# A change to a kernel

A Trainium2 kernel in raw Bass. Each change is traced through the code before it is run; then its result is given, and at the end why.

## The inputs

From the reference program:

~~~python
kernel_name = 'mk_gnn_resnorm_d4_gnn_r8_ae1fa6'
~~~

The reference program's inputs, by name, type and shape:

~~~text
x: float32 [12500, 16]
src: int32 [400000]
dst: int32 [400000]
edge_attr_16: float32 [400000, 16]
edge_type_230: int32 [400000]
edge_type_90: int32 [400000]
edge_weight: float32 [400000]
L0_gnn_W1: float32 [16, 128]
L0_gnn_b1: float32 [128]
L0_gnn_W2: float32 [128, 256]
L0_gnn_b2: float32 [256]
L0_gnn_root: float32 [16, 16]
L1_gnn_W1: float32 [32, 16]
L1_gnn_b1: float32 [32]
L1_gnn_W2: float32 [16, 32]
L1_gnn_b2: float32 [16]
L2_gnn_rel_weight: float32 [230, 16, 16]
L2_gnn_loop_weight: float32 [16, 16]
L2_gnn_rel_emb: float32 [230, 16]
L3_gnn_Ws: float32 [16, 16]
L3_gnn_Wa: float32 [1, 48]
L3_gnn_weight: float32 [30, 16, 16]
L3_gnn_w_comp: float32 [90, 30]
~~~

## The kernel

This version passes the check below. Parts that the changes do not touch are left out, as marked.

~~~python
from contextlib import ExitStack
import numpy as np
import concourse.bass as bass
from concourse import mybir
F32 = mybir.dt.float32
I32 = mybir.dt.int32
BF16 = mybir.dt.bfloat16
F16 = mybir.dt.float16
F32R = mybir.dt.float32r
ALU = mybir.AluOpType
ACT = mybir.ActivationFunctionType
AXX = mybir.AxisListType.X
P = 128
EVENTS = [
    "order_in", "order_psum", "order_known", "sort_counts_in", "sort_tri_in", "sort_tri_psum", "sort_starts",
    "pool_consts", "kb2_clear", "b2_vt", "zeroed", "w_staged", "split_done", "parts1", "parts2", "parts3", "parts4", "dst_used", "same_in", "b2_o",
    "wrel_psum", "wrel_sb", "wvec_psum", "wvec_sb", "tri_in", "tri_psum", "end_ready", "root_t", "root_vt", "root_o",
    "root_used", "cnt_sqrt_in", "cnt_sqrt", "deg_in", "deg_sqrt", "c1_v", "c1_t", "c1_vt", "c1_h", "c1_relu", "c1_o",
    "c1_used", "lp_v", "lp_t", "lp_vt", "lp_o", "lp_used", "log_in", "log_sqrt", "log_rat", "log_ln", "lp_n2",
    "lp_tanh", "agg_n2", "agg_n",
] + ["ln_in", "ln_out"] \
  + ["tab", "strad_in", "strad_out", "strad_used", "out_ready"]
def build_gnn(nc, x, src, dst, attr, type230, type90, weight, w0a, b0a, w0b, b0b, root0,
              w1a, b1a, w1b, b1b, relw, loopw, relemb, Ws, Wa, bases, comp, out):
    N, C = x.shape
    E = src.shape[0]
    HID = w0a.shape[1]
    CC = C * C
# ... lines 29 to 32 left out
    TILES = E // P
    CH = 25
    NCH = TILES // CH
    S = 5
    IT = NCH // S
    assert CH * NCH == TILES and S * IT == NCH
    NQ, NJ = 125, 100
    assert NQ * NJ == N
    PAIRS = [(2 * j, min(2, CH - 2 * j)) for j in range((CH + 1) // 2)]
    NPR = len(PAIRS)
    QUADS = [(4 * i, min(4, CH - 4 * i)) for i in range((CH + 3) // 4)]
    NQD = len(QUADS)
    RH = R2 // 2
    assert 2 * RH == R2 and RH <= P
    NF = NJ * C
    BLK = [(8 * C * b, min(8 * C, NF - 8 * C * b)) for b in range((NF + 8 * C - 1) // (8 * C))]
    CW = [17, 16, 16, 17, 32]
    GW = [32, 16, 16, 16, 17]
    GA = [32, 16, 16, 17, 17]
    CI = [16, 0, 0, 17, 16]
    PK = [0, 12, 12, 5, 7]
    NPK = max(PK)
    def first_pick(l):
        return CH - PK[l]
    BK, JR = 5, NJ // 5
    JC = C * JR
    PW = [0, C, C, C, C + 1]
    PCOL = [(w * JR + 1) // 2 * 2 for w in PW]
    GRP = [(0, 3), (3, 3), (6, 3), (9, 3)]
    RGRP = [[], [], [], [(0, 3), (3, 2)], [(0, 2), (2, 2), (4, 2), (6, 1)]]
    NPG = [len(g) for g in RGRP]
    NGR = len(GRP)
    HALF = [(0, 12), (12, CH - 12)]
    NCOL = NPK
    PRIOR = [3, 3, 2, 2, 5]
    PICKED = [1, 2, 3, 4]
    RPK = max(PK[3:])
    assert max(n * PW[l] * JR for l in (3, 4) for _, n in RGRP[l]) <= 1600
    LOADS = [2, 2, 2, 1, 2]
    NAT = (CH + 7) // 8
    GROUPS = [[(slice(k, CH, 8), len(range(k, CH, 8))) for k in range(8)], None, None] + [
        [(slice(CH - PK[l] + t, CH - PK[l] + t + n), n) for t, n in RGRP[l]] + [(slice(t, t + n), n) for t, n in QUADS] for l in (3, 4)]
    BANKS = [[(2 * (k % 2), 2) for k in range(8)], None, None, [(0, 3), (4, 2)] + [(4 * (i % 2), 4) for i in range(6)] + [(3, 1)],
             [(4, 2), (6, 2), (0, 2), (2, 1)] + [((2 * i + 4) % 8, 2) for i in range(6)] + [(0, 1)]]
    MATS = [0, 3, 4]
    SB = [25, 25, 25, 25, 15]
    SP_BLOCKS = [[(r, min(SB[l], NJ - r)) for r in range(0, NJ, SB[l])] for l in range(5)]
    CURV, MIN_NORM, BALL_EPS, EPS, LN_EPS = 0.01, 1e-10, 1e-5, 1e-6, 1e-5
    SC = float(np.sqrt(CURV))
    BIG = 1e38
    MAGIC = 1.5 * 2 ** 23
    def mat_base(l):
        return sum(NCH * len(GROUPS[k]) for k in MATS if k < l)
    MFREE = 16
    FLIPS = [1, 3, 4]
    def flip_rounds(l):
        cols = NCOL * NCH if l == 1 else TILES
        blocks = [(P * b, min(P, cols - P * b)) for b in range((cols + P - 1) // P)]
        return [blocks[r:r + 16] for r in range(0, len(blocks), 16)]
    def flip_base(l):
        return sum(len(flip_rounds(k)) for k in FLIPS if k < l)
    def half_of(l, t):
        return int(l == 0 and t % 8 >= 4)
    def gathers(l, s):
        cols = [j for j in range(CH) if not first_pick(l) <= j < first_pick(l) + PK[l]]
        return [[j for j in cols if half_of(l, j) == h] for h in range(2)]
    def ga_base(l, h):
        return [16 * IT * sum(len(gathers(k, s)[h]) for k in range(l)) for s in range(S)]
    def hot_base(l):
        return NCH * (NGR * min(l - 1, 2) + max(l - 3, 0))
    def row_base(l):
        return 16 * IT * (min(l - 1, 2) + 2 * max(l - 3, 0))
    def ld_base(l):
        return 16 * IT * sum(LOADS[:l])
    with ExitStack() as ctx:
        def sb(name, shape, dt=F32):
            return ctx.enter_context(nc.sbuf_tensor(name, shape, dt))
        def sem(name):
            return ctx.enter_context(nc.semaphore(name))
        seg_dram = [nc.dram_tensor(f"running{l}", (E, CW[l]), F32, kind="Internal").ap() for l in range(5)]
        tab_dram = [nc.dram_tensor(f"table{l}", (N, GW[l]), F32, kind="Internal").ap() for l in range(5)]
        RECW = C + 5
        W_WGT, W_SRC, W_T2, W_T3, W_DST = range(C, C + 5)
        sorted_dram = nc.dram_tensor("sorted_edges", (E, RECW), F32, kind="Internal").ap()
        term_dram = nc.dram_tensor("edge_term", (E,), F32, kind="Internal").ap()
        code_dram = nc.dram_tensor("pick_codes", (NCH, NCOL * P), F16, kind="Internal").ap()
        type_dram = [nc.dram_tensor(f"edge_types{l}", (NCH, CH * P), BF16, kind="Internal").ap() for l in (3, 4)]
        cursor_dram = nc.dram_tensor("cursors", (N + P, 1), F32, kind="Internal").ap()
        wrel_dram = nc.dram_tensor("wrel", (C, R3, C), F32, kind="Internal").ap()
        PS = ctx.enter_context(nc.psum_tensor("PS", [P, 8, 512], F32))
        PSF = PS.rearrange("p b n -> p (b n)") if hasattr(PS, "rearrange") else PS[:].rearrange("p b n -> p (b n)")
        idx = sb("idx", [P, S, CH], I32)
        DIST = max(CH * P, BK * NPK * P // 2)
# ... lines 126 to 135 left out
        term = sb("term", [P, S, CH])
        ws8 = sb("ws8", [P, P])
        termw = sb("termw", [P, 8])
        wgt = sb("wgt", [P, S, CH])
        msg = sb("msg", [P, 3, CH * 32])
        acc = sb("acc", [P, 3, 32 * (CH + 1)])
        mask = sb("mask", [P, 3, 17 * (CH + 1)], BF16)
        same = sb("same", [P, TILES], BF16)
# ... lines 144 to 146 left out
        LOOP = late[:, 0:NF]
        Z = late[:, NF:2 * NF]
        ohq = wide[:, 3200:4800].bitcast(BF16)[:, 0:CH * NQ].rearrange("p (t q) -> p t q", q=NQ)
        atT = sb("atT", [P, 512])
        sml = sb("sml", [P, 12, CH])
        HALVES = [0, 0, 0, 2, 1]
        hot = sb("hot", [P, max(BK * NPK * P, max(HALVES[l] * CH * P + BK * PK[l] * P for l in (3, 4)))], F32R)
        poneh = hot[:, 0:BK * NPK * P].rearrange("p (m n) -> p m n", m=BK)
        def type_hots(l):
            return hot[:, 0:HALVES[l] * CH * P].rearrange("p (h n) -> p h n", h=HALVES[l])
        def pick_hots(l):
            c0 = HALVES[l] * CH * P
            return hot[:, c0:c0 + BK * PK[l] * P].rearrange("p (m n) -> p m n", m=BK)
# ... lines 160 to 174 left out
        iota_f = sb("iota_f", [P, P])
# ... lines 176 to 204 left out
        X = sb("X", [P, NF])
        BASE = sb("BASE", [P, NF])
        Y = sb("Y", [P, NF])
# ... lines 208 to 230 left out
        loaded = [sem(f"loaded{s}") for s in range(S)]
        att_in = [sem(f"att_in{s}") for s in range(S)]
        gathered = [[sem(f"gathered{h}_{s}") for s in range(S)] for h in range(2)]
        stored = [sem(f"stored{s}") for s in range(S)]
        chunks_done = sem("chunks_done")
        masked = sem("masked")
        scanned = sem("scanned")
        term_ready = sem("term_ready")
        term_st = [sem(f"term_st{s}") for s in range(S)]
        pool_chunks = sem("pool_chunks")
        node_rows = sem("node_rows")
        at_psum, at_sb = sem("at_psum"), sem("at_sb")
        h_psum, h_sb = sem("h_psum"), sem("h_sb")
        mats, mats_free = sem("mats"), sem("mats_free")
# ... lines 245 to 261 left out
        ev = {n: sem("ev_" + n) for n in EVENTS}
        def e_view(a, k0):
            return a.rearrange("(p t) -> p t", p=P)[:, bass.ds(k0, CH)]
        def gatv(s, l):
            return (gat if l else gat0)[:, s, 0:CH * GA[l]].rearrange("p (t c) -> p t c", c=GA[l])
        def matv(l, j, n):
            K, b = CI[l], BANKS[l][j][0]
            if j < NPG[l]:
                return PS[:, b:b + n, 0:PW[l] * JR].rearrange("p t (c r) -> p t c r", r=JR)
            if l == 3:
                return PS[:, b:b + n, 0:C * K].rearrange("p t (o i) -> p t o i", i=K)
            return PSF[:, 512 * b:512 * b + n * CC].rearrange("p (t o i) -> p t o i", t=n, i=K)
        HOME = [0, 1, 0, 1, 2]
        def msgv(s, l):
            return msg[:, HOME[s], 0:CH * CW[l]].rearrange("p (t c) -> p t c", c=CW[l])
        def accv(s, l):
            return acc[:, HOME[s], 0:CW[l] * (CH + 1)].rearrange("p (c t) -> p t c", t=CH + 1)
        def maskv(s):
            return mask[:, HOME[s], :].rearrange("p (c t) -> p c t", t=CH + 1)
        def nodes(a, w=C):
            return a.rearrange("p (r c) -> p r c", c=w)
        def bc_c(a, w=C):
            return a.unsqueeze(2).to_broadcast([a.shape[0], a.shape[1], w])
        def bc_r(a, n):
            return a.unsqueeze(1).to_broadcast([a.shape[0], n, a.shape[1]])
        iota_ps = PS[:, 7, P:2 * P]
        iota_jr = PS[:, 7, 512 - JR:512]
        block = ctx.enter_context(nc.Block())
        n_w = [0]
        @block.sync
        def _(sp):
            def load_dst(of):
                for to, frm in ((big2[:, 0:TILES].bitcast(I32), of), (nxt[0:P - 1, :], of[1:P, 0:1]),
                                (nxt[P - 1:P, :], of[P - 1:P, TILES - 1:TILES])):
                    sp.dma_start(to, frm, allow_slow_non_contiguous=True).then_inc(dld, 16)
# ... lines 297 to 305 left out
            def w(to, of):
                sp.dma_start(to, of, allow_slow_non_contiguous=True).then_inc(wld, 16)
                n_w[0] += 1
# ... lines 309 to 314 left out
            with sp.If(resort):
# ... lines 316 to 320 left out
                for sweep in range(2):
                    sp.wait_ge(ev["sort_counts_in" if sweep == 0 else "sort_starts"], 1)
                    sp.dma_start(cursor_dram[0:N].rearrange("(q r) a -> q (r a)", q=NQ), cnt[0:NQ, :]).then_inc(cur_set, 16)
                    with sp.Fori(0, TILES) as t:
                        sp.wait_ge(tile_free, t + (TILES * sweep + 1))
                        sp.sem_inc(sp_steps, 1)
                        sp.dma_start(recd[:, :], dstt[:, bass.ds(t, 1)], allow_slow_non_contiguous=True).then_inc(dst_in[sweep], 16)
                        if sweep:
                            for i, (to, a) in enumerate(pieces):
# ... lines 330 to 338 left out
            def load(l, it, s):
                k0 = it * (S * CH) + CH * s
                sp.wait_ge(chunks_done, it * S + (NCH * l + s + 1))
                sp.sem_inc(sp_steps, 1)
                edge_words = [(idx, src, W_SRC)]
                if l <= 2:
                    edge_words.append((wgt, weight, W_WGT))
                with sp.If(resort):
                    of = rect[:, bass.ds(k0, CH), :]
                    for to, _, k in edge_words:
                        o = of[:, :, k:k + 1]
                        sp.dma_start(to[:, s, :].unsqueeze(2), o if to is wgt else o.bitcast(I32),
                                     allow_slow_non_contiguous=True).then_inc(loaded[s], 16)
                with sp.Else():
                    for to, a, _ in edge_words:
                        sp.dma_start(to[:, s, :], e_view(a, k0)).then_inc(loaded[s], 16)
                if l == 4:
                    sp.dma_start(term[:, s, :], e_view(term_dram, k0)).then_inc(loaded[s], 16)
            def attributes(it, s):
                k0 = it * (S * CH) + CH * s
                to = att[:, s, :].rearrange("p (t c) -> p t c", c=C)
                with sp.If(resort):
                    sp.dma_start(to, rect[:, bass.ds(k0, CH), 0:C]).then_inc(att_in[s], 16)
                with sp.Else():
                    sp.dma_start(to, attr.rearrange("(p t) c -> p t c", p=P)[:, bass.ds(k0, CH), :]).then_inc(att_in[s], 16)
            def store(l, it, s):
                k0 = it * (S * CH) + CH * s
                if l == 0:
                    sp.wait_ge(term_ready, it * S + (s + 2))
                    sp.dma_start(e_view(term_dram, k0), term[:, s, :]).then_inc(term_st[s], 16)
                sp.wait_ge(chunks_done, it * S + (NCH * l + s + 1 + S))
                sp.dma_start(seg_dram[l].rearrange("(p t) c -> p t c", p=P)[:, bass.ds(k0, CH), :],
                             msgv(s, l)).then_inc(stored[s], 16)
            LAG = 3
            def spread_rows(l, it, s):
                sp.wait_ge(rows_used, it * S + ((l - 1) * NCH + s + 1 + S - PRIOR[s]))
                if l >= 3:
                    c0, w = (NPK - PK[l]) * P, PK[l] * P
                    sp.dma_start(rcodes[:, HOME[s], 0:w],
                                 code_dram[bass.ds(it * S + s, 1), c0:c0 + w].rearrange("a n -> (a n)").partition_broadcast(P)
                                 ).then_inc(rows_in[s], 16)
                n = NCOL * P if l <= 2 else CH * P
                of = code_dram if l <= 2 else type_dram[l - 3]
                sp.dma_start((rows_h if l <= 2 else rows_b)[:, HOME[s], 0:n],
                             of[bass.ds(it * S + s, 1), :].rearrange("a n -> (a n)").partition_broadcast(P)
                             ).then_inc(rows_in[s], 16)
            def flip(l):
                y = FLIPS.index(l)
                a, k = {1: (src, W_SRC), 3: (type230, W_T2), 4: (type90, W_T3)}[l]
                with sp.If(resort):
                    sp.dma_start(words, rect[:, :, k].bitcast(I32), allow_slow_non_contiguous=True).then_inc(sld, 16)
                with sp.Else():
                    sp.dma_start(words, a.rearrange("(p t) -> p t", p=P)).then_inc(sld, 16)
                sp.wait_ge(flip_sb, flip_base(l) + len(flip_rounds(l)))
                to = (code_dram if l == 1 else type_dram[l - 3]).rearrange("k (t p) -> (k t) p", p=P)
                of = (flip_h if l == 1 else flip_b)
                rows = NCOL * NCH if l == 1 else TILES
                b = rows // P
                sp.dma_start(to[0:b * P].rearrange("(b r) p -> r b p", r=P),
                             of[:, 0:b * P].rearrange("r (b p) -> r b p", p=P)).then_inc(flip_st, 16)
                sp.dma_start(to[b * P:rows], of[0:rows - b * P, b * P:b * P + P]).then_inc(flip_st, 16)
                sp.wait_ge(flip_st, 32 * y + 32)
            def table(i, of):
                sp.wait_ge(ev["tab"], i + 1)
                sp.dma_start(tab_dram[i].rearrange("(q r) c -> q (r c)", q=NQ), of).then_inc(tab_st, 16)
# ... lines 404 to 543 left out
        def _(pe):
            def transposes(of, ready):
                for b, (c0, n) in enumerate(BLK):
                    last = pe.transpose(PS[0:n, 4 + b // 4, (b % 4) * P:(b % 4) * P + NQ],
                                        of[0:NQ, c0:c0 + n], ident[0:NQ, 0:NQ])
                last.then_inc(ready, 1)
            def node_product(kron, done, of=VT):
                for b, (c0, n) in enumerate(BLK):
                    last = pe.matmul(PSF[0:NQ, c0:c0 + n], of[0:n, b, :], kron[0:n, 0:n], start=True, stop=True)
                last.then_inc(done, 1)
            def straddle(l):
                pe.wait_ge(ev["strad_in"], l + 1)
                for b, (r0, n) in enumerate(SP_BLOCKS[l]):
                    last = pe.matmul(PS[0:NQ, b, 0:n * CW[l]], ohqL[:, :], big2[:, r0 * CW[l]:(r0 + n) * CW[l]],
                                     start=True, stop=True)
                last.then_inc(ev["strad_out"], 1)
# ... lines 560 to 594 left out
            def mats_wait(l, m, it, j):
                n, (b, w) = len(BANKS[l]), BANKS[l][j]
                ago = next(d for d in range(1, n + 1) if BANKS[l][j - d][0] < b + w and b < sum(BANKS[l][j - d]))
                pe.wait_ge(mats_free, it * (S * n) + (m + MFREE + j - ago + 1))
            NG0 = len(GROUPS[0])
            with pe.Fori(0, IT) as it:
                def turn_attributes(s):
                    pe.wait_ge(att_in[s], it * 16 + 16)
                    for b in range(4):
                        n = min(8 * C, CH * C - 8 * C * b)
                        last = pe.transpose(PS[0:n, 6, b * P:b * P + P], att[:, s, 8 * C * b:8 * C * b + n], ident[:, :])
                    last.then_inc(at_psum, 1)
# ... lines 607 to 611 left out
                    def hidden(k):
                        n = P * GROUPS[0][k][1]
                        pe.matmul(PS[:, 4 + k % 2, 0:n], w0blk[:, k, :], atT[:, 0:n], start=True, stop=True).then_inc(h_psum, 1)
# ... lines 615 to 644 left out
            def flip(l):
                of, one = (flat_h, identh) if l == 1 else (flat_b, identb)
                pe.wait_ge(flat_ready, FLIPS.index(l) + 1)
                for r, blocks in enumerate(flip_rounds(l)):
                    if r:
                        pe.wait_ge(flip_sb, flip_base(l) + r)
                    for b, (c0, n) in enumerate(blocks):
                        last = pe.matmul(PS[0:n, 4 + b // 4, b % 4 * P:b % 4 * P + P], of[:, c0:c0 + n], one[:, :],
                                         start=True, stop=True)
                    last.then_inc(flip_psum, 1)
            def pick_pass(l):
                y = PICKED.index(l)
                pe.wait_ge(ev[f"parts{l}"], 1)
                with pe.Fori(0, IT) as it:
                    for s in range(S):
                        for i, (t0, n) in enumerate(GRP):
                            pe.wait_ge(poneh_ready, it * (S * NGR) + (NGR * (y * NCH + s) + i + 1))
                            back = i - 1 if i >= 2 else max(k for k in range(NGR) if k % 2 == i) + 1 - NGR
                            pe.wait_ge(picks_free, it * (S * NGR) + (NGR * (y * NCH + s) + NGR + back))
                            for u in range(n):
                                o = PS[:, 4 * (i % 2) + u, 0:JC]
# ... lines 666 to 702 left out
            def relation_pass(l):
                halves = 2 if l == 3 else 1
                K = RH if l == 3 else R3
# ... lines 706 to 711 left out
                with pe.Fori(0, IT) as it:
                    for s in range(S):
                        pe.wait_ge(poneh_ready, it * S + (hot_base(l) + s + 1))
                        for i, (t0, n) in enumerate(RGRP[l]):
                            mats_wait(l, c0 + ng * s, it, i)
                            for u in range(n):
                                o = PS[:, BANKS[l][i][0] + u, 0:pc]
# ... lines 719 to 724 left out
                        for i, (t0, n) in enumerate(QUADS):
                            for b, (h0, _) in enumerate(HALF):
                                if t0 == h0:
                                    pe.wait_ge(oneh_ready, it * (S * 2) + (o0 + 2 * s + b + 1))
                            mats_wait(l, c0 + ng * s, it, pg + i)
                            for u in range(n):
                                b = BANKS[l][pg + i][0]
# ... lines 732 to 744 left out
            straddle(4)
        @block.scalar
        def _(act):
            act.wait_ge(ev["w_staged"], 1)
            act.wait_ge(ev["zeroed"], 1)
            def run_mask(l, it, s):
                act.wait_ge(chunks_done, it * S + (NCH * l + s + S - 1))
                act.activation(maskv(s)[:, :, 1:CH + 1], bc_r(same[:, bass.ds(it * (S * CH) + CH * s, CH)], 17),
                               ACT.Identity).then_inc(masked, 1)
            act.wait_ge(ev["same_in"], 1)
            with act.Fori(0, IT) as it:
                for s in range(S):
                    act.wait_ge(at_psum, it * S + (s + 1))
                    act.copy(atT[:, 0:3 * P], PS[:, 6, 0:3 * P])
                    act.copy(atT[0:C, 3 * P:4 * P], PS[0:C, 6, 3 * P:4 * P]).then_inc(at_sb, 1)
                    run_mask(0, it, s)
                    for k, (_, n) in enumerate(GROUPS[0]):
                        act.wait_ge(h_psum, it * (S * len(GROUPS[0])) + (len(GROUPS[0]) * s + k + 1))
                        if k == 0:
                            act.wait_ge(term_st[s], it * 16 + 16)
                            act.copy(term[:, s, :], PS[:, 6, 0:CH]).then_inc(term_ready, 1)
                        act.activation(hsb[:, k % 2, 0:n * P], PS[:, 4 + k % 2, 0:n * P], ACT.Relu,
                                       bias=b0a_sb[:, 0:1]).then_inc(h_sb, 1)
            def root_of(wait, to, of, done, n=1):
                act.wait_ge(ev[wait], n)
                act.activation(to, of, ACT.Sqrt).then_inc(ev[done], 1)
            def flip(l):
                to = flip_h if l == 1 else flip_b
                for r, blocks in enumerate(flip_rounds(l)):
                    act.wait_ge(flip_psum, flip_base(l) + r + 1)
                    for b in range(0, len(blocks), 4):
                        c0, n = blocks[b][0], sum(k == P for _, k in blocks[b:b + 4]) * P
                        if n:
                            last = act.copy(to[:, c0:c0 + n], PS[:, 4 + b // 4, 0:n])
                    b, (c0, n) = len(blocks) - 1, blocks[-1]
                    if n < P:
                        last = act.copy(to[0:n, c0:c0 + P], PS[0:n, 4 + b // 4, b % 4 * P:b % 4 * P + P])
                    last.then_inc(flip_sb, 1)
            root_of("cnt_sqrt_in", na[0:NQ, 1, :], na[0:NQ, 0, :], "cnt_sqrt")
            flip(1)
            root_of("deg_in", na[0:NQ, 1, :], na[0:NQ, 0, :], "deg_sqrt")
            root_of("ln_in", na[0:NQ, 3, :], na[0:NQ, 2, :], "ln_out", 1)
            def pick_digits(l):
                y = PICKED.index(l)
                with act.Fori(0, IT) as it:
                    for s in range(S):
                        act.wait_ge(rows_in[s], it * 16 + (row_base(l) + 16))
                        code = rows_h[:, HOME[s], :]
                        for m in range(BK):
                            last = act.activation(pdist[:, m, :], code[:, 0:NPK * P], ACT.Abs, bias=negbank[:, m:m + 1])
                        last.then_inc(rows_used, 1)
                        act.drain()
                        for i, (t0, n) in enumerate(GRP):
                            act.wait_ge(picks, it * (S * NGR) + (NGR * (y * NCH + s) + i + 1))
                            c = slice(t0 * P, t0 * P + n * P)
                            act.activation(poneh[:, :, c], pdist[:, :, c], ACT.Relu, bias=ones_col[:, 0:1],
                                           scale=-1.0).then_inc(poneh_ready, 1)
                        run_mask(l, it, s)
                        act.drain()
            pick_digits(1)
            act.wait_ge(ev["c1_h"], 1)
            h1T = big2[:, 0:NJ // 4 * NQ].rearrange("p (q n) -> p q n", n=NQ)
            for b in range(7):
                n = min(4, NJ // 4 - 4 * b)
# ... lines 809 to 822 left out
            def norms(n):
                act.wait_ge(norm2, n)
                act.activation(sml[:, 2, :], sml[:, 1, :], ACT.Sqrt)
                act.drain()
                act.activation(sml[:, 3, :], sml[:, 2, :], ACT.Tanh, scale=SC).then_inc(tanhs, 1)
            def running_out(l, it, s):
                act.wait_ge(scanned, it * S + (NCH * (l - 3) + s + 1))
                act.wait_ge(stored[(2, 3, 0, 1, 4)[s]], it * 16 + 16 * (IT * l + 1 + (s in (2, 3))))
                act.copy(msgv(s, l), accv(s, l)[:, 1:CH + 1, :]).then_inc(chunks_done, 1)
            def one_hots(l, it, s, peeled):
                o0, ng = mat_base(l), len(GROUPS[l])
                halves = 2 if l == 3 else 1
                w = PK[l] * P
                rdist, rhot, oneh = rdists[l - 3], pick_hots(l), type_hots(l)
                act.wait_ge(rows_in[s], it * 32 + (row_base(l) + 32))
                for m in range(BK):
                    act.activation(rdist[:, m, :], rcodes[:, HOME[s], 0:w], ACT.Abs, bias=negbank[:, m:m + 1])
                for h in range(halves):
                    last = act.activation(dist[:, h, :], rows_b[:, HOME[s], :], ACT.Abs, bias=negrel[:, h:h + 1])
                last.then_inc(rows_used, 1)
                act.drain()
                act.wait_ge(mats, it * (S * ng) + (o0 + ng * s - ng + NPG[l]))
                act.activation(rhot, rdist, ACT.Relu, bias=ones_col[:, 0:1], scale=-1.0).then_inc(poneh_ready, 1)
                for b, (t0, n) in enumerate(HALF):
                    if b == 1 and l == 3:
                        if s >= 2:
                            running_out(3, it, s - 2)
                        elif not peeled:
                            running_out(3, it - 1, s + S - 2)
                        if s or not peeled:
                            norms(it * S + s)
                    act.wait_ge(mats, it * (S * ng) + (o0 + ng * s - ng + (NPG[l] + 3, ng)[b]))
                    c = slice(t0 * P, t0 * P + n * P)
                    act.activation(oneh[:, 0:halves, c], dist[:, 0:halves, c], ACT.Relu,
                                   bias=ones_col[:, 0:1], scale=-1.0).then_inc(oneh_ready, 1)
                if l == 4 and s:
                    running_out(4, it, s - 1)
                elif l == 4 and not peeled:
                    running_out(4, it - 1, S - 1)
                run_mask(l, it, s)
                act.drain()
# ... lines 864 to 868 left out
            running_out(3, IT - 1, S - 2)
            norms(NCH)
            running_out(3, IT - 1, S - 1)
            flip(4)
            root_of("agg_n2", na[0:NQ, 5, :], na[0:NQ, 4, :], "agg_n")
            root_of("ln_in", na[0:NQ, 3, :], na[0:NQ, 2, :], "ln_out", 3)
            for s in range(S):
                one_hots(4, 0, s, peeled=True)
            with act.Fori(1, IT) as it:
                for s in range(S):
                    one_hots(4, it, s, peeled=False)
            running_out(4, IT - 1, S - 1)
            root_of("ln_in", na[0:NQ, 3, :], na[0:NQ, 2, :], "ln_out", 4)
        @block.vector
        def _(dve):
            Q = slice(0, NQ)
            def then(ins):
                dve.drain()
                return ins
# ... lines 888 to 909 left out
            def turned(t, vt, to=VT):
                dve.wait_ge(ev[t], 1)
                dve.tensor_copy(to[:, 0:12, :].rearrange("p (b q) n -> p b q n", q=4),
                                PS[:, 4:7, :].rearrange("p b (q n) -> p b q n", q=4)[:, :, :, 0:NQ])
                n = BLK[12][1]
                dve.tensor_copy(to[0:n, 12, :], PS[0:n, 7, 0:NQ]).then_inc(ev[vt], 1)
            turned("root_t", "b2_vt")
            D = dst_now
            T = big2[:, 0:TILES]
            def take_dst():
                then(dve.tensor_copy(D, T.bitcast(I32)))
                then(dve.tensor_copy(nsc[:, 2:3], nxt[:, :]))
# ... lines 922 to 1004 left out
            def split(to, n, p0=0, p1=P):
                r = spl_r[p0:p1, 0:n]
                then(dve.tensor_copy(to[0], r))
                then(dve.tensor_tensor(to[1], r, to[0].bitcast(F32), ALU.subtract))
            def turned_pairs(a):
                return a.rearrange("p (i o) -> p o i", i=C)
            def pairs(a):
                return a.rearrange("p (o i) -> p o i", i=C)
# ... lines 1013 to 1033 left out
            def sums_free(l, it, s):
                dve.wait_ge(chunks_done, it * S + (S + NCH * l + s + 1 - PRIOR[s]))
            def message_free(l, it, s):
                dve.wait_ge(stored[(2, 3, 0, 1, 4)[s]], it * 16 + 16 * (IT * l + 1 + (s in (2, 3))))
            def scans(l, it, s):
                W = CW[l]
                dve.wait_ge(masked, it * S + (NCH * l + s + 1))
                for c0 in range(0, W, 17 if W == 17 else C):
                    n = min(17 if W == 17 else C, W - c0) * (CH + 1)
                    a = acc[:, HOME[s], c0 * (CH + 1):c0 * (CH + 1) + n]
                    last = dve.tensor_tensor_scan(a, mask[:, HOME[s], 0:n], a, 0.0, ALU.mult, ALU.add)
                if l >= 3:
                    last.then_inc(scanned, 1)
                dve.drain()
                dve.tensor_copy(accv((s + 1) % S, l)[:, 0, :], accv(s, l)[:, CH, :])
                if l >= 3:
                    return
                message_free(l, it, s)
                dve.tensor_copy(msgv(s, l), accv(s, l)[:, 1:CH + 1, :]).then_inc(chunks_done, 1)
                dve.drain()
            def chunk_in(l, it, s):
                dve.drain()
                dve.wait_ge(loaded[s], it * (16 * LOADS[l]) + (ld_base(l) + 16 * LOADS[l]))
            def columns_in(l, it, s, h):
                n = 16 * len(gathers(l, s)[h])
                dve.wait_ge(gathered[h][s], it * n + (ga_base(l, h)[s] + n))
            def nodes_of_bank(l, it, s, iota):
                n = PK[l]
                r = rsel[:, bass.ds(it * (S * NPK) + (NPK * s + NPK - n), n)]
                then(dve.tensor_tensor(sel[:, 0:n], bc_r(iota, n), bc_c(r, JR), ALU.is_equal))
                dve.drain()
            def matrices(l, it, s, col, amid=None):
                c0, groups = mat_base(l), GROUPS[l]
                g, m = gatv(s, l), msgv(s, l) if l == 3 else accv(s, l)[:, 1:CH + 1, :]
                K = CI[l]
                pg = NPG[l]
                def products(j):
                    n = groups[j][1]
                    if j < pg:
                        return rprod[:, j % 2, 0:n * PW[l] * JR].rearrange("p (t c r) -> p t c r", t=n, r=JR)
                    if pg:
                        return rprod[:, j % 2, 0:n * C * K].rearrange("p (t o i) -> p t o i", t=n, i=K)
                    return prod[:, j % 2, 0:n * C * K].rearrange("p (t o i) -> p t o i", t=n, i=K)
                def reduce(j):
                    to = g[:, groups[j][0], 0:PW[l]] if j < pg else m[:, groups[j][0], col:col + C]
                    dve.tensor_reduce(to, products(j), AXX, ALU.add)
                for j, (tiles, n) in enumerate(groups):
                    if j == pg:
                        if pg:
                            reduce(j - 1)
                        columns_in(l, it, s, 0)
                    if l == 0 and j == 4:
                        columns_in(l, it, s, 1)
                    if l == 3 and j == pg + 1:
                        message_free(l, it, s)
                    dve.wait_ge(mats, it * (S * len(groups)) + (c0 + len(groups) * s + j + 1))
                    if j < pg:
                        t0 = RGRP[l][j][0]
                        xs = sel[:, t0:t0 + n].unsqueeze(2).to_broadcast([P, n, PW[l], JR])
                    else:
                        xs = g[:, tiles, 0:K].unsqueeze(2).to_broadcast([P, n, C, K])
                    dve.tensor_tensor(products(j), matv(l, j, n), xs, ALU.mult).then_inc(mats_free, 1)
                    if j and j != pg:
                        reduce(j - 1)
                    if amid is not None and j >= pg:
                        amid(j - pg)
                    dve.drain()
                then(reduce(len(groups) - 1))
# ... lines 1102 to 1107 left out
                def whole(to, of, d):
                    then(dve.tensor_scalar(to, of, 1.0 / d, 0.5 / d - 0.5, ALU.mult, ALU.add))
                    then(dve.tensor_scalar(to, to, MAGIC, None, ALU.add))
                    then(dve.tensor_scalar(to, to, -MAGIC, None, ALU.add))
# ... lines 1112 to 1121 left out
            def flat_types(l):
                dve.wait_ge(sld, 16 * FLIPS.index(l) + 16)
                then(dve.tensor_copy(flat_b, words))
                dve.drain()
                dve.sem_inc(flat_ready, 1)
                dve.wait_ge(flip_psum, flip_base(l) + len(flip_rounds(l)))
            with dve.Fori(0, IT) as it:
                for s in range(S):
# ... lines 1130 to 1132 left out
                    def one_hots(j):
                        k = bass.ds(it * (S * CH) + CH * s, CH)
                        if j == 3:
                            dve.wait_ge(hist_done, it * S + (s + 1))
                            dve.tensor_tensor(ohq[:, :, :], bc_r(iota_ps[:, 0:NQ], CH), bc_c(dq[:, k], NQ), ALU.is_equal)
                            dve.tensor_tensor(ohr[:, :, :], bc_r(iota_ps[:, 0:NJ], CH), bc_c(dr[:, k], NJ),
                                              ALU.is_equal).then_inc(ohr_built, 1)
                    matrices(0, it, s, 0, one_hots)
                    then(dve.tensor_tensor(a[:, :, 0:C], a[:, :, 0:C], gatv(s, 0)[:, :, C:2 * C], ALU.add))
                    scans(0, it, s)
            dve.wait_ge(hist_done, NCH + 1)
            dve.tensor_copy(cnt[Q, :], PS[0:NQ, 7, 0:NJ])
            dve.drain()
# ... lines 1146 to 1158 left out
            def segment(l):
                tail = msgv(S - 1, l)[:, CH - 1, :]
                W = CW[l]
                dve.drain()
                dve.wait_ge(chunks_done, S + NCH * (l + 1))
                then(dve.tensor_tensor(big2[:, 0:NJ * W].rearrange("p (r c) -> p r c", c=W),
                                       ohrL[:, :].unsqueeze(2).to_broadcast([P, NJ, W]),
                                       tail.unsqueeze(1).to_broadcast([P, NJ, W]), ALU.mult))
                dve.sem_inc(ev["strad_in"], 1)
                if l == 0:
                    pick_codes()
                if l in (2, 3):
                    flat_types(l + 1)
                v = big1[Q, 0:NJ * W].rearrange("p (r c) -> p r c", c=W)
                dve.wait_ge(node_rows, 16 * NJ * (l + 1))
                then(dve.tensor_tensor(v, v, bc_c(has[Q, :], W), ALU.mult))
                dve.wait_ge(ev["strad_out"], l + 1)
                for b, (r0, n) in enumerate(SP_BLOCKS[l]):
                    o = big1[Q, r0 * W:(r0 + n) * W]
                    dve.tensor_tensor(o, o, PS[0:NQ, b, 0:n * W], ALU.add)
                dve.drain()
                dve.sem_inc(ev["strad_used"], 1)
                return v
            def layer_norm(i, y):
                yv = nodes(y)
                zv = nodes(Z[Q, :])
                then(dve.tensor_reduce(na[Q, 0, :], yv, AXX, ALU.add))
                then(dve.tensor_scalar(na[Q, 1, :], na[Q, 0, :], 1.0 / C, None, ALU.mult))
                then(dve.tensor_tensor(yv, yv, bc_c(na[Q, 1, :]), ALU.subtract))
                then(dve.tensor_tensor(zv, yv, yv, ALU.mult))
                then(dve.tensor_reduce(na[Q, 0, :], zv, AXX, ALU.add))
                then(dve.tensor_scalar(na[Q, 2, :], na[Q, 0, :], 1.0 / C, LN_EPS, ALU.mult, ALU.add))
                dve.sem_inc(ev["ln_in"], 1)
                dve.wait_ge(ev["ln_out"], i + 1)
                then(dve.reciprocal(na[Q, 4, :], na[Q, 3, :]))
                then(dve.tensor_tensor(nodes(X[Q, :]), yv, bc_c(na[Q, 4, :]), ALU.mult))
# ... lines 1195 to 1204 left out
            def table_parts(l):
                w, n = PW[l], PCOL[l]
                k = w * JR
                r = big2[Q, 0:BK * n]
                for m in range(BK):
                    dve.tensor_copy(r[:, m * n:m * n + k].rearrange("p (c r) -> p c r", c=w),
                                    tabo[Q, m * k:m * k + k].rearrange("p (r c) -> p c r", c=w))
                dve.drain()
                then(dve.tensor_copy(tparts[Q, 0, 0:BK * n], r))
                then(dve.tensor_tensor(tparts[Q, 1, 0:BK * n], r, tparts[Q, 0, 0:BK * n].bitcast(F32), ALU.subtract))
                dve.sem_inc(ev[f"parts{l}"], 1)
            def gcn_pass(l):
                n = PK[l]
                y = PICKED.index(l)
                then(dve.tensor_copy(iota_jr, iota_f[:, 0:JR]))
                def pick_sum(s, i):
                    t0, w = GRP[i]
                    return dve.tensor_reduce(gatv(s, l)[:, CH - n + t0:CH - n + t0 + w, :], chosen[:, i % 2, 0:w], AXX, ALU.add)
                with dve.Fori(0, IT) as it:
                    for s in range(S):
                        chunk_in(l, it, s)
                        nodes_of_bank(l, it, s, iota_jr)
                        for i, (t0, w) in enumerate(GRP):
                            dve.wait_ge(picks, it * (S * NGR) + (NGR * (y * NCH + s) + NGR + i + 1))
                            b = 4 * (i % 2)
                            dve.tensor_tensor(chosen[:, i % 2, 0:w], PS[:, b:b + w, 0:JC].rearrange("p t (c r) -> p t c r", r=JR),
                                              sel[:, t0:t0 + w].unsqueeze(2).to_broadcast([P, w, C, JR]), ALU.mult
                                              ).then_inc(picks_free, 1)
                            if i:
                                pick_sum(s, i - 1)
                            dve.drain()
                        pick_sum(s, NGR - 1)
                        dve.drain()
                        columns_in(l, it, s, 0)
                        then(dve.tensor_tensor(accv(s, l)[:, 1:CH + 1, :], gatv(s, l),
                                               wgt[:, s, :].unsqueeze(2).to_broadcast([P, CH, C]), ALU.mult))
                        scans(l, it, s)
            then(dve.tensor_tensor(nodes(tabo[Q, 0:NF]), nodes(X[Q, :]), bc_c(dis[Q, :]), ALU.mult))
            dve.sem_inc(ev["tab"], 1)
            table_parts(1)
            gcn_pass(1)
            v = segment(1)
# ... lines 1247 to 1263 left out
            def norm2_of(xv):
                then(dve.tensor_tensor(nodes(Y[Q, :]), xv, xv, ALU.mult))
                then(dve.tensor_reduce(na[Q, 7, :], nodes(Y[Q, :]), AXX, ALU.add))
                then(dve.tensor_scalar(na[Q, 0, :], na[Q, 7, :], MIN_NORM, None, ALU.max))
# ... lines 1268 to 1313 left out
            def finish(it, s, j):
                m = msgv(s, 3)
                mv = m[:, :, 0:C]
                if j == 2:
                    dve.wait_ge(tanhs, it * S + (s + 1))
                    then(dve.reciprocal(sml[:, 4, :], sml[:, 2, :]))
                    dve.scalar_tensor_tensor(sml[:, 4, :], sml[:, 4, :], 1.0 / SC, sml[:, 3, :], ALU.mult, ALU.mult)
                if j == 3:
                    then(dve.tensor_tensor(sml[:, 5, :], sml[:, 4, :], sml[:, 4, :], ALU.mult))
                    dve.scalar_tensor_tensor(sml[:, 5, :], sml[:, 5, :], -CURV, sml[:, 0, :], ALU.mult, ALU.mult)
                if j == 4:
                    then(dve.tensor_scalar(sml[:, 5, :], sml[:, 5, :], 1.0, EPS, ALU.add, ALU.add))
                    dve.reciprocal(sml[:, 5, :], sml[:, 5, :])
                if j == 5:
                    sums_free(3, it, s)
                    dve.tensor_scalar(accv(s, 3)[:, 1:CH + 1, C], sml[:, 5, :], 2.0, None, ALU.mult)
                    then(dve.scalar_tensor_tensor(sml[:, 6, :], sml[:, 5, :], 2.0, sml[:, 4, :], ALU.mult, ALU.mult))
                    dve.tensor_tensor(accv(s, 3)[:, 1:CH + 1, 0:C], mv, bc_c(sml[:, 6, :]), ALU.mult)
                if j == 6:
                    scans(3, it, s)
            def hyper_chunk(it, s, amid):
                mv = msgv(s, 3)[:, :, 0:C]
                sq = prod[:, 0, 0:CH * C].rearrange("p (t c) -> p t c", c=C)
                chunk_in(3, it, s)
                nodes_of_bank(3, it, s, iota_f[:, 0:JR])
                matrices(3, it, s, 0, amid)
                then(dve.tensor_tensor(sq, mv, mv, ALU.mult))
                then(dve.tensor_reduce(sml[:, 0, :], sq, AXX, ALU.add))
                dve.tensor_scalar(sml[:, 1, :], sml[:, 0, :], MIN_NORM, None, ALU.max).then_inc(norm2, 1)
            for s in range(S):
                hyper_chunk(0, s, (lambda j, s=s: finish(0, s - 1, j)) if s else None)
            with dve.Fori(1, IT) as it:
                for s in range(S):
                    hyper_chunk(it, s, lambda j, s=s: finish(it - (s == 0), (s - 1) % S, j))
            for j in range(NQD):
                finish(IT - 1, S - 1, j)
# ... lines 1350 to 1359 left out
            G = BASE
# ... lines 1361 to 1389 left out
            dve.tensor_copy(t4[:, :, 0:C], nodes(X[Q, :]))
            for k, to in ((0, t4[:, :, C]), (2, na[Q, 15, :])):
                then(dve.tensor_tensor(yv, nodes(X[Q, :]), bc_r(wvec[Q, C * k:C * k + C], NJ), ALU.mult))
                then(dve.tensor_reduce(to, yv, AXX, ALU.add))
            dve.sem_inc(ev["tab"], 1)
            table_parts(4)
            with dve.Fori(0, IT) as it:
                for s in range(S):
                    m = accv(s, 4)[:, 1:CH + 1, :]
                    chunk_in(4, it, s)
                    nodes_of_bank(4, it, s, iota_f[:, 0:JR])
                    sums_free(4, it, s)
                    def whole_term(i):
                        if i == 1:
                            dve.tensor_tensor(sml[:, 1, :], term[:, s, :], gatv(s, 4)[:, :, C], ALU.add)
                    matrices(4, it, s, C, whole_term)
                    then(dve.tensor_tensor(m[:, :, 0:C], m[:, :, C:2 * C], bc_c(sml[:, 1, :]), ALU.mult))
                    scans(4, it, s)
            v = segment(4)
            then(dve.tensor_tensor(yv, v[:, :, C:2 * C], bc_c(na[Q, 15, :]), ALU.mult))
            then(dve.tensor_tensor(yv, yv, v[:, :, 0:C], ALU.add))
            then(dve.tensor_tensor(yv, yv, nodes(X[Q, :]), ALU.add))
            layer_norm(3, Y[Q, :])
            dve.sem_inc(ev["out_ready"], 1)
_INS = ["x", "src", "dst", "edge_attr_16", "edge_type_230", "edge_type_90", "edge_weight",
# ... lines 1415 to 1418 left out
def kernel(**inputs):
# ... lines 1420 to 1425 left out
    for name in _INS:
        a = _np.ascontiguousarray(inputs[name])
        arrays[f"in_{name}"] = a
        args.append(nc.dram_tensor(f"in_{name}", a.shape, _mybir.dt.from_np(a.dtype), kind="ExternalInput").ap())
    o = nc.dram_tensor("out_x", inputs["x"].shape, _mybir.dt.float32, kind="ExternalOutput").ap()
# ... lines 1431 to 1434 left out
~~~

## The check

Each version is built for the chip and then run in the instruction-level simulator with its race detector on. The run must end, and the outputs must be finite and agree with the reference within bounds. A version can fail by a data race, a semaphore race, a deadlock, NaN or inf, wrong values, a read of memory that it has not written, or a refusal by the build. The simulator fills memory that was never written with NaN and refuses most reads of bytes that still belong to an earlier tile.

## Change 1, to the kernel above

~~~diff
--- before.py
+++ after.py
@@ -18,7 +18,7 @@
     "root_used", "cnt_sqrt_in", "cnt_sqrt", "deg_in", "deg_sqrt", "c1_v", "c1_t", "c1_vt", "c1_h", "c1_relu", "c1_o",
     "c1_used", "lp_v", "lp_t", "lp_vt", "lp_o", "lp_used", "log_in", "log_sqrt", "log_rat", "log_ln", "lp_n2",
     "lp_tanh", "agg_n2", "agg_n",
-] + ["ln_in", "ln_out"] \
+] + ["ln_in", "ln_out", "banks_set"] \
   + ["tab", "strad_in", "strad_out", "strad_used", "out_ready"]
 def build_gnn(nc, x, src, dst, attr, type230, type90, weight, w0a, b0a, w0b, b0b, root0,
               w1a, b1a, w1b, b1b, relw, loopw, relemb, Ws, Wa, bases, comp, out):
@@ -73,7 +73,7 @@
     GROUPS = [[(slice(k, CH, 8), len(range(k, CH, 8))) for k in range(8)], None, None] + [
         [(slice(CH - PK[l] + t, CH - PK[l] + t + n), n) for t, n in RGRP[l]] + [(slice(t, t + n), n) for t, n in QUADS] for l in (3, 4)]
     BANKS = [[(2 * (k % 2), 2) for k in range(8)], None, None, [(0, 3), (4, 2)] + [(4 * (i % 2), 4) for i in range(6)] + [(3, 1)],
-             [(4, 2), (6, 2), (0, 2), (2, 1)] + [((2 * i + 4) % 8, 2) for i in range(6)] + [(0, 1)]]
+             [(0, 2), (2, 2), (4, 2), (6, 1)] + [(2 * (i % 3), 2) for i in range(6)] + [(6, 1)]]
     MATS = [0, 3, 4]
     SB = [25, 25, 25, 25, 15]
     SP_BLOCKS = [[(r, min(SB[l], NJ - r)) for r in range(0, NJ, SB[l])] for l in range(5)]
@@ -235,6 +235,7 @@
         chunks_done = sem("chunks_done")
         masked = sem("masked")
         scanned = sem("scanned")
+        act_steps = sem("act_steps")
         term_ready = sem("term_ready")
         term_st = [sem(f"term_st{s}") for s in range(S)]
         pool_chunks = sem("pool_chunks")
@@ -276,8 +277,20 @@
             return msg[:, HOME[s], 0:CH * CW[l]].rearrange("p (t c) -> p t c", c=CW[l])
         def accv(s, l):
             return acc[:, HOME[s], 0:CW[l] * (CH + 1)].rearrange("p (c t) -> p t c", t=CH + 1)
-        def maskv(s):
-            return mask[:, HOME[s], :].rearrange("p (c t) -> p c t", t=CH + 1)
+        MASK_BANK = [[None] * 5, [3, 7, 3, 7, None], [3, 7, 3, 7, None], [None] * 5, [7] * 5]
+        FLATC = [17, 16, 16, 17, 16]
+        def mask_flat(l, s):
+            n, b = FLATC[l] * (CH + 1), MASK_BANK[l][s]
+            return mask[:, HOME[s], 0:n] if b is None else PS[:, b, 0:n]
+        def maskv(l, s):
+            return mask_flat(l, s).rearrange("p (c t) -> p c t", t=CH + 1)
+        def chunk_wgt(l, s):
+            b = MASK_BANK[l][s]
+            return wgt[:, s, :] if b is None else PS[:, b, 420:420 + CH]
+        def iota_jr(l, s):
+            b = MASK_BANK[l][s] if l in (1, 2) else None
+            return iota_f[:, 0:JR] if b is None else PS[:, b, 512 - JR:512]
+        fac_ps = PS[:, 7, 420:420 + CH]
         def nodes(a, w=C):
             return a.rearrange("p (r c) -> p r c", c=w)
         def bc_c(a, w=C):
@@ -285,7 +298,6 @@
         def bc_r(a, n):
             return a.unsqueeze(1).to_broadcast([a.shape[0], n, a.shape[1]])
         iota_ps = PS[:, 7, P:2 * P]
-        iota_jr = PS[:, 7, 512 - JR:512]
         block = ctx.enter_context(nc.Block())
         n_w = [0]
         @block.sync
@@ -748,8 +760,15 @@
             act.wait_ge(ev["w_staged"], 1)
             act.wait_ge(ev["zeroed"], 1)
             def run_mask(l, it, s):
-                act.wait_ge(chunks_done, it * S + (NCH * l + s + S - 1))
-                act.activation(maskv(s)[:, :, 1:CH + 1], bc_r(same[:, bass.ds(it * (S * CH) + CH * s, CH)], 17),
+                if l == 4:
+                    act.wait_ge(scanned, it * S + (NCH + s))
+                else:
+                    act.wait_ge(chunks_done, it * S + (NCH * l + s + S - 1))
+                if l in (1, 2) and MASK_BANK[l][s] is not None:
+                    act.sem_inc(act_steps, 1)
+                    act.wait_ge(loaded[s], it * (16 * LOADS[l]) + (ld_base(l) + 16 * LOADS[l]))
+                    act.copy(chunk_wgt(l, s), wgt[:, s, :])
+                act.activation(maskv(l, s)[:, :, 1:CH + 1], bc_r(same[:, bass.ds(it * (S * CH) + CH * s, CH)], FLATC[l]),
                                ACT.Identity).then_inc(masked, 1)
             act.wait_ge(ev["same_in"], 1)
             with act.Fori(0, IT) as it:
@@ -786,9 +805,11 @@
             root_of("ln_in", na[0:NQ, 3, :], na[0:NQ, 2, :], "ln_out", 1)
             def pick_digits(l):
                 y = PICKED.index(l)
+                act.wait_ge(ev["banks_set"], l)
                 with act.Fori(0, IT) as it:
                     for s in range(S):
                         act.wait_ge(rows_in[s], it * 16 + (row_base(l) + 16))
+                        run_mask(l, it, s)
                         code = rows_h[:, HOME[s], :]
                         for m in range(BK):
                             last = act.activation(pdist[:, m, :], code[:, 0:NPK * P], ACT.Abs, bias=negbank[:, m:m + 1])
@@ -799,7 +820,6 @@
                             c = slice(t0 * P, t0 * P + n * P)
                             act.activation(poneh[:, :, c], pdist[:, :, c], ACT.Relu, bias=ones_col[:, 0:1],
                                            scale=-1.0).then_inc(poneh_ready, 1)
-                        run_mask(l, it, s)
                         act.drain()
             pick_digits(1)
             act.wait_ge(ev["c1_h"], 1)
@@ -872,6 +892,7 @@
             flip(4)
             root_of("agg_n2", na[0:NQ, 5, :], na[0:NQ, 4, :], "agg_n")
             root_of("ln_in", na[0:NQ, 3, :], na[0:NQ, 2, :], "ln_out", 3)
+            act.wait_ge(ev["banks_set"], 3)
             for s in range(S):
                 one_hots(4, 0, s, peeled=True)
             with act.Fori(1, IT) as it:
@@ -1037,11 +1058,12 @@
                 dve.wait_ge(stored[(2, 3, 0, 1, 4)[s]], it * 16 + 16 * (IT * l + 1 + (s in (2, 3))))
             def scans(l, it, s):
                 W = CW[l]
-                dve.wait_ge(masked, it * S + (NCH * l + s + 1))
-                for c0 in range(0, W, 17 if W == 17 else C):
-                    n = min(17 if W == 17 else C, W - c0) * (CH + 1)
-                    a = acc[:, HOME[s], c0 * (CH + 1):c0 * (CH + 1) + n]
-                    last = dve.tensor_tensor_scan(a, mask[:, HOME[s], 0:n], a, 0.0, ALU.mult, ALU.add)
+                if l in (0, 3):
+                    dve.wait_ge(masked, it * S + (NCH * l + s + 1))
+                n = FLATC[l] * (CH + 1)
+                for c0 in range(0, W * (CH + 1), n):
+                    a = acc[:, HOME[s], c0:c0 + n]
+                    last = dve.tensor_tensor_scan(a, mask_flat(l, s), a, 0.0, ALU.mult, ALU.add)
                 if l >= 3:
                     last.then_inc(scanned, 1)
                 dve.drain()
@@ -1216,14 +1238,19 @@
             def gcn_pass(l):
                 n = PK[l]
                 y = PICKED.index(l)
-                then(dve.tensor_copy(iota_jr, iota_f[:, 0:JR]))
+                for s in range(2):
+                    dve.memset(maskv(l, s)[:, :, 0], 0.0)
+                    dve.tensor_copy(iota_jr(l, s), iota_f[:, 0:JR])
+                dve.drain()
+                dve.sem_inc(ev["banks_set"], 1)
                 def pick_sum(s, i):
                     t0, w = GRP[i]
                     return dve.tensor_reduce(gatv(s, l)[:, CH - n + t0:CH - n + t0 + w, :], chosen[:, i % 2, 0:w], AXX, ALU.add)
                 with dve.Fori(0, IT) as it:
                     for s in range(S):
                         chunk_in(l, it, s)
-                        nodes_of_bank(l, it, s, iota_jr)
+                        dve.wait_ge(masked, it * S + (NCH * l + s + 1))
+                        nodes_of_bank(l, it, s, iota_jr(l, s))
                         for i, (t0, w) in enumerate(GRP):
                             dve.wait_ge(picks, it * (S * NGR) + (NGR * (y * NCH + s) + NGR + i + 1))
                             b = 4 * (i % 2)
@@ -1236,8 +1263,7 @@
                         pick_sum(s, NGR - 1)
                         dve.drain()
                         columns_in(l, it, s, 0)
-                        then(dve.tensor_tensor(accv(s, l)[:, 1:CH + 1, :], gatv(s, l),
-                                               wgt[:, s, :].unsqueeze(2).to_broadcast([P, CH, C]), ALU.mult))
+                        then(dve.tensor_tensor(accv(s, l)[:, 1:CH + 1, :], gatv(s, l), bc_c(chunk_wgt(l, s)), ALU.mult))
                         scans(l, it, s)
             then(dve.tensor_tensor(nodes(tabo[Q, 0:NF]), nodes(X[Q, :]), bc_c(dis[Q, :]), ALU.mult))
             dve.sem_inc(ev["tab"], 1)
@@ -1335,7 +1361,7 @@
                 mv = msgv(s, 3)[:, :, 0:C]
                 sq = prod[:, 0, 0:CH * C].rearrange("p (t c) -> p t c", c=C)
                 chunk_in(3, it, s)
-                nodes_of_bank(3, it, s, iota_f[:, 0:JR])
+                nodes_of_bank(3, it, s, iota_jr(3, s))
                 matrices(3, it, s, 0, amid)
                 then(dve.tensor_tensor(sq, mv, mv, ALU.mult))
                 then(dve.tensor_reduce(sml[:, 0, :], sq, AXX, ALU.add))
@@ -1393,17 +1419,21 @@
                 then(dve.tensor_reduce(to, yv, AXX, ALU.add))
             dve.sem_inc(ev["tab"], 1)
             table_parts(4)
+            dve.memset(maskv(4, 0)[:, :, 0], 0.0)
+            dve.drain()
+            dve.sem_inc(ev["banks_set"], 1)
             with dve.Fori(0, IT) as it:
                 for s in range(S):
                     m = accv(s, 4)[:, 1:CH + 1, :]
                     chunk_in(4, it, s)
-                    nodes_of_bank(4, it, s, iota_f[:, 0:JR])
+                    nodes_of_bank(4, it, s, iota_jr(4, s))
                     sums_free(4, it, s)
                     def whole_term(i):
                         if i == 1:
-                            dve.tensor_tensor(sml[:, 1, :], term[:, s, :], gatv(s, 4)[:, :, C], ALU.add)
+                            dve.wait_ge(masked, it * S + (NCH * 4 + s + 1))
+                            dve.tensor_tensor(fac_ps, term[:, s, :], gatv(s, 4)[:, :, C], ALU.add)
                     matrices(4, it, s, C, whole_term)
-                    then(dve.tensor_tensor(m[:, :, 0:C], m[:, :, C:2 * C], bc_c(sml[:, 1, :]), ALU.mult))
+                    then(dve.tensor_tensor(m[:, :, 0:C], m[:, :, C:2 * C], bc_c(fac_ps), ALU.mult))
                     scans(4, it, s)
             v = segment(4)
             then(dve.tensor_tensor(yv, v[:, :, C:2 * C], bc_c(na[Q, 15, :]), ALU.mult))
~~~

### Trace

1. Hunks in order.
 - EVENTS gains `banks_set`.
 - `BANKS[4]` is rewritten: picks at (0,2),(2,2),(4,2),(6,1), six quads at 0,2,4,0,2,4 and the last at (6,1).
 - A new semaphore `act_steps` appears.
 - `maskv` becomes `maskv(l, s)`. Masks go to PSUM bank 3 or 7 for l=1,2 with s<4, and to bank 7 for all of l=4. `chunk_wgt`, `iota_jr(l, s)` and `fac_ps` are added.
 - `run_mask` gets a `scanned` wait for l=4, and a `loaded` wait plus a weight copy for l=1,2.
 - In `pick_digits` the mask moves to the front, behind a `banks_set` wait. l=4 waits `banks_set` 3.
 - `scans` waits `masked` only for l=0,3 and uses flat masks of `FLATC[l]*26`.
 - `gcn_pass` does memsets, iota copies and an early `masked` wait.
 - Before the l=4 loop comes a memset; the loop waits `masked` in `whole_term`, and puts the factor in PSUM.

2. Layout inside a bank. The mask takes 16*26 = 416 words, 0:416. The weights or factor take 420:445. iota takes 492:512 (JR=20). All are disjoint and inside 512. PS is fp32, so every ScalarE and VectorE write there is 4-byte, as the Trainium skill's page on PSUM demands.

3. Operands. The scan has the mask from PSUM and `a` from SBUF. The weight product has `gatv` in SBUF and `chunk_wgt` in PSUM. `sel` has iota in PSUM and `rsel` in SBUF. The l=4 product has `m` in SBUF and `fac_ps` in PSUM. No VectorE instruction takes two PSUM tensors, so the second-input-reads-zero rule is not met.

4. Is every mask word written before a scan? ScalarE writes t=1..25 of each of 16 rows, and column 0 comes from memset. For l=1,2 the loop `for s in range(2)` covers bank 3 (s=0) and bank 7 (s=1), and s=2,3 reuse them. s=4 stays in SBUF home 2, where column 0 is as in pass 0, since `run_mask` writes only 1:26. `straddle(1)` later overwrites bank 3 columns 0:400, but `gcn_pass(2)` repeats the memset. l=4 memsets bank 7. For l=4, W*26 = 832 gives two scans of 416 on one mask; l=3 gives one scan of 442. Values agree with the old per-channel reset.

5. Can ScalarE and VectorE meet in bank 3 or 7 during l=1,2? Let g be the global chunk. `run_mask` waits `chunks_done` for g+4. Chunk g's completion makes the count S+g+1, so g-2 is finished.
 - s=0: VectorE may be on s=4 (SBUF mask) while ScalarE writes bank 3.
 - s=1: VectorE is on s=0, bank 3; ScalarE writes bank 7.
 - s=2: chunk s=0 is done; VectorE is on bank 7, ScalarE on bank 3.
 - s=3: chunk s=1 is done; VectorE is on bank 3, ScalarE on bank 7.
 - s=4: ScalarE writes SBUF only.

 VectorE touches chunk g's bank only after `dve.wait_ge(masked, it * S + (NCH * l + s + 1))`, which precedes `nodes_of_bank`. Its last touch, the scan, is drained before the copy that increments `chunks_done`. TensorE picks use banks 0-2 and 4-6 (`b = 4*(i%2)`, three columns). No pair shares a bank.

6. Weight copy. ScalarE reads `wgt[:, s, :]` after `loaded[s]` reaches `it*32 + ld_base + 32`, the same total VectorE uses. Both wgt and idx loads exist for l<=2, so the count is reached. The next overwrite by `load` waits `chunks_done` for chunk g-5, which follows VectorE's `masked` wait and so ScalarE's read. The increment sits on the later activation of the strict-FIFO engine, so the copy has ended too.

7. Does the moved `run_mask` close a cycle? ScalarE needs g-2 done before emitting hots for g. VectorE's chunks up to g-1 need only hots and masks already issued. `load(g)` needs g-5 done. `spread_rows` needs `rows_used` of two or more chunks back. The SP loop that interleaves them is left out; each printed wait looks backwards, so no cycle shows.

8. Pass starts. `gcn_pass(1)` writes banks 3 and 7. Could ScalarE still be in `flip(1)`? `layer_norm` waits `ln_out`, which ScalarE issues after `flip(1)`. `straddle(0)` bank 3 results were awaited by `strad_out` and drained. TensorE, released by `parts1`, starts at banks 0-2 and 4-6. ScalarE waits `banks_set` l, giving counts 1, 2 and 3 in order; each increment follows a drain. Before l=4, `flip(4)` precedes `agg_n` and `ln_out` 3 on ScalarE, and VectorE needs those before the memset.

9. l=4 bank 7 is shared by all chunks. ScalarE waits `scanned` for it*S+NCH+s: l=3 gives NCH and the earlier l=4 chunks give the rest, so chunk g-1's last scan is complete. First trip: 0+NCH. it=1, s=0: NCH+5, five chunks. Last: NCH + NCH-1. After that scan VectorE does only SBUF copies, SBUF `sel` and matrix groups in banks 0-6 until `whole_term` i==1, which waits `masked` for this chunk. `fac_ps` is written after that, drained, read, and then the scan follows. ScalarE does not return to bank 7 until `scanned` rises. The bank is handed over strictly.

10. Does the early `masked` wait in `whole_term` deadlock? ScalarE reaches `run_mask(4)` after both one-hot halves (waits on `mats` of the previous chunk only) and `running_out(4, s-1)`, which needs the same `scanned` value and an older store. That store waits an older `chunks_done`, by ScalarE itself. Nothing there needs VectorE past group pg+1 of chunk s.

11. New `BANKS[4]`. There are 11 groups. A quad is 4*256 words = 2 banks; a pick pair is 340 words in each of 2 banks; the single quad and single pick take bank 6. `mats_wait` distances: j=0 looks to previous j=7 (ago 4), j=3 to previous 10 (4), j=4 to j=0 (4), j=7 to j=4 (3), j=10 to j=3 (7). Each is the latest user of those banks, and no group spans two earlier owners. VectorE frees group j-ago before it waits for j, so the ring moves. Bank 7 is never named. `straddle(4)` has 7 blocks, banks 0-6, and comes after all scans.

12. `iota_ps` (bank 7, 128:256) is now overwritten by pass 1. Its printed uses are in pass 0, before this. Lines in and near `pick_codes` are left out, but that runs in `segment(0)`, still earlier. The new signature of `maskv` matches every printed call.

13. No fault follows from the printed lines. The riskiest access is ScalarE's l=4 mask write into the one bank 7, closed by `act.wait_ge(scanned, it * S + (NCH + s))` together with the `masked` wait ahead of `fac_ps`. What remains is the unseen SP loop and unseen users of old names. The forecast is a pass.

Verdict before the run: it passes the check (chance of passing: 86 in 100).

### Result

The version passed the check. It also gave the right result on a Trainium2 chip.

## Why change 1 passed

A near version failed with a data race:

~~~text
PsumBankConflict: PSUM bank conflict (core 0): Activation WRITE(PS) and the earlier DVE READ(PS) both use PSUM bank 7, partitions 0-31, and nothing orders them: the earlier instruction is DVE instruction #2986 and engine Activation is only synchronized with DVE instructions through #2975.
Prior Instruction I-11299 : DVE TensorTensor out=[dt.float32@sel_set:[[240, 128], [1, 240]]] in=[dt.float32@PS_set+4076:[[4096, 128], [0, 12], [1, 20]], dt.bfloat16@rsel_set:R[DVE_tmp_11304][[1500, 128], [1, 12], [0, 20]]] op=AluOpType.is_equal 
[cut]
~~~

From that version to this one (the hunks that bear on the fault; 7 others are left out):

~~~diff
--- before.py
+++ after.py
@@ -278,18 +278,18 @@
         def accv(s, l):
             return acc[:, HOME[s], 0:CW[l] * (CH + 1)].rearrange("p (c t) -> p t c", t=CH + 1)
-        MASK_AT = [{}, {0: (3, 0), 1: (7, 76)}, {0: (3, 0), 1: (7, 76)},
-                   {0: (3, 272), 1: (6, 272), 2: (7, 272)}, {0: (7, 0), 1: (7, 208)}]
-        FLATC = [17, 16, 16, 9, 8]
-        def mask_flat(l, k):
-            n = FLATC[l] * (CH + 1)
-            if k not in MASK_AT[l]:
-                return mask[:, k, 0:n]
-            b, c0 = MASK_AT[l][k]
-            return PS[:, b, c0:c0 + n]
+        MASK_BANK = [[None] * 5, [3, 7, 3, 7, None], [3, 7, 3, 7, None], [None] * 5, [7] * 5]
+        FLATC = [17, 16, 16, 17, 16]
+        def mask_flat(l, s):
+            n, b = FLATC[l] * (CH + 1), MASK_BANK[l][s]
+            return mask[:, HOME[s], 0:n] if b is None else PS[:, b, 0:n]
         def maskv(l, s):
-            return mask_flat(l, HOME[s]).rearrange("p (c t) -> p c t", t=CH + 1)
-        def wgt_ps(s):
-            return PS[:, 7, HOME[s] * CH:HOME[s] * CH + CH]
-        fac_ps = [None, None, None, PS[:, 5, 400:400 + CH], PS[:, 7, 440:440 + CH]]
+            return mask_flat(l, s).rearrange("p (c t) -> p c t", t=CH + 1)
+        def chunk_wgt(l, s):
+            b = MASK_BANK[l][s]
+            return wgt[:, s, :] if b is None else PS[:, b, 420:420 + CH]
+        def iota_jr(l, s):
+            b = MASK_BANK[l][s] if l in (1, 2) else None
+            return iota_f[:, 0:JR] if b is None else PS[:, b, 512 - JR:512]
+        fac_ps = PS[:, 7, 420:420 + CH]
         def nodes(a, w=C):
             return a.rearrange("p (r c) -> p r c", c=w)
@@ -299,6 +299,4 @@
             return a.unsqueeze(1).to_broadcast([a.shape[0], n, a.shape[1]])
         iota_ps = PS[:, 7, P:2 * P]
-        def iota_jr(l):
-            return PS[:, 5 if l == 3 else 7, 512 - JR:512]
         block = ctx.enter_context(nc.Block())
         n_w = [0]
@@ -763,9 +761,12 @@
             act.wait_ge(ev["zeroed"], 1)
             def run_mask(l, it, s):
-                act.wait_ge(chunks_done, it * S + (NCH * l + s + S - 1))
-                if l in (1, 2):
+                if l == 4:
+                    act.wait_ge(scanned, it * S + (NCH + s))
+                else:
+                    act.wait_ge(chunks_done, it * S + (NCH * l + s + S - 1))
+                if l in (1, 2) and MASK_BANK[l][s] is not None:
                     act.sem_inc(act_steps, 1)
                     act.wait_ge(loaded[s], it * (16 * LOADS[l]) + (ld_base(l) + 16 * LOADS[l]))
-                    act.copy(wgt_ps(s), wgt[:, s, :])
+                    act.copy(chunk_wgt(l, s), wgt[:, s, :])
                 act.activation(maskv(l, s)[:, :, 1:CH + 1], bc_r(same[:, bass.ds(it * (S * CH) + CH * s, CH)], FLATC[l]),
                                ACT.Identity).then_inc(masked, 1)
@@ -805,7 +806,9 @@
             def pick_digits(l):
                 y = PICKED.index(l)
+                act.wait_ge(ev["banks_set"], l)
                 with act.Fori(0, IT) as it:
                     for s in range(S):
                         act.wait_ge(rows_in[s], it * 16 + (row_base(l) + 16))
+                        run_mask(l, it, s)
                         code = rows_h[:, HOME[s], :]
                         for m in range(BK):
@@ -818,5 +821,4 @@
                             act.activation(poneh[:, :, c], pdist[:, :, c], ACT.Relu, bias=ones_col[:, 0:1],
                                            scale=-1.0).then_inc(poneh_ready, 1)
-                        run_mask(l, it, s)
                         act.drain()
             pick_digits(1)
@@ -1242,5 +1239,9 @@
                 n = PK[l]
                 y = PICKED.index(l)
-                pass_constants(l)
+                for s in range(2):
+                    dve.memset(maskv(l, s)[:, :, 0], 0.0)
+                    dve.tensor_copy(iota_jr(l, s), iota_f[:, 0:JR])
+                dve.drain()
+                dve.sem_inc(ev["banks_set"], 1)
                 def pick_sum(s, i):
                     t0, w = GRP[i]
@@ -1249,5 +1250,6 @@
                     for s in range(S):
                         chunk_in(l, it, s)
-                        nodes_of_bank(l, it, s, iota_jr(l))
+                        dve.wait_ge(masked, it * S + (NCH * l + s + 1))
+                        nodes_of_bank(l, it, s, iota_jr(l, s))
                         for i, (t0, w) in enumerate(GRP):
                             dve.wait_ge(picks, it * (S * NGR) + (NGR * (y * NCH + s) + NGR + i + 1))
@@ -1262,6 +1264,5 @@
                         dve.drain()
                         columns_in(l, it, s, 0)
-                        dve.wait_ge(masked, it * S + (NCH * l + s + 1))
-                        then(dve.tensor_tensor(accv(s, l)[:, 1:CH + 1, :], gatv(s, l), bc_c(wgt_ps(s)), ALU.mult))
+                        then(dve.tensor_tensor(accv(s, l)[:, 1:CH + 1, :], gatv(s, l), bc_c(chunk_wgt(l, s)), ALU.mult))
                         scans(l, it, s)
             then(dve.tensor_tensor(nodes(tabo[Q, 0:NF]), nodes(X[Q, :]), bc_c(dis[Q, :]), ALU.mult))
~~~

The weakest place is ScalarE writing mask and weights into a PSUM bank that VectorE also reads. The simulator's message shows the rule: two engines in one bank and quadrant must be ordered. The Trainium skill's PSUM page agrees, different columns included.

In the near version `wgt_ps(s)` was always in bank 7, and `iota_jr(l)` was also in bank 7 for passes 1 and 2. `run_mask` waits only for chunk g-2, and VectorE waited `masked` after `nodes_of_bank`. The message reads `PS_set+4076` = 7*512+492, the iota. Its output of 240 = 12*20 fits a pass with PK 12. The colliding Activation write is likely `act.copy(wgt_ps(s), wgt[:, s, :])`; the message does not name which one.

Here `MASK_BANK` gives `[3, 7, 3, 7, None]`, and each bank has its own iota and weights. `dve.wait_ge(masked, it * S + (NCH * l + s + 1))` stands before `nodes_of_bank(l, it, s, iota_jr(l, s))`. While VectorE may still be in chunk g-1, ScalarE writes the other bank or SBUF. In pass 4, with one bank, `act.wait_ge(scanned, it * S + (NCH + s))` and the `masked` wait before `fac_ps` hand bank 7 over.

The trace in hindsight. The forecast was right. Step 5 decided it, with step 9 for pass 4. Recounted: `chunks_done` at g+4 does mean g-2 finished; the distances 4, 4, 4, 3 and 7 in step 11 and the 416-word masks hold. Step 3 is false in part: "The weight product has `gatv` in SBUF and `chunk_wgt` in PSUM" and "`sel` has iota in PSUM". With s=4 in passes 1 and 2, `MASK_BANK` is None, so both operands are in SBUF; iota is also in SBUF in passes 3 and 4. "The scan has the mask from PSUM" fails likewise: the mask is in SBUF in passes 0 and 3, and for s=4 in passes 1 and 2. Its conclusion survives. Step 7 rested on the left-out SP loop and step 12 on lines near `pick_codes`; the pass settles both for this input. Step 8 did not examine the start of pass 2, whose preceding lines are left out.

To carry over. When masks, weights or constants move into PSUM, list for each bank every engine's accesses, constants at other columns included, and check that the handover wait precedes the reader's first touch of that bank rather than only the moved operand.
